# A change to a kernel

A Trainium2 kernel in raw Bass. Each change is traced through the code before it is run; then its result is given, and at the end why.

## The inputs

From the reference program:

~~~python
kernel_name = 'mk_cond_seq_d2_seqx_r2_87fb6e'
~~~

The reference program's inputs, by name, type and shape:

~~~text
x: float32 [8, 512, 512]
cond_2048: float32 [8, 1024]
mask_BxSx1_fk1: float32 [8, 512, 1]
mask_BxS_ik0: int32 [8, 512]
L0_cond_ln_w: float32 [512]
L0_cond_ln_b: float32 [512]
L0_cond_Wq: float32 [512, 512]
L0_cond_bq: float32 [512]
L0_cond_Wk: float32 [512, 512]
L0_cond_bk: float32 [512]
L0_cond_Wv: float32 [512, 512]
L0_cond_bv: float32 [512]
L0_cond_W_emb: float32 [1024, 1024]
L0_cond_b_emb: float32 [1024]
L0_cond_ln2_w: float32 [512]
L0_cond_ln2_b: float32 [512]
L0_cond_W_out: float32 [512, 512]
L0_cond_b_out: float32 [512]
L1_cond_norm_scale: float32 [512]
L1_cond_norm_bias: float32 [512]
L1_cond_Wq: float32 [512, 512]
L1_cond_bq: float32 [512]
L1_cond_Wk: float32 [512, 512]
L1_cond_bk: float32 [512]
L1_cond_Wv: float32 [512, 512]
L1_cond_bv: float32 [512]
L1_cond_film_emb_W: float32 [1024, 1024]
L1_cond_film_emb_b: float32 [1024]
L1_cond_film_norm_scale: float32 [512]
L1_cond_film_norm_bias: float32 [512]
L1_cond_film_out_W: float32 [512, 512]
L1_cond_film_out_b: float32 [512]
~~~

## The kernel

This version passes the check below. Parts that the changes do not touch are left out, as marked.

~~~python
from contextlib import ExitStack
import concourse.bass as bass
from concourse import mybir
P = 128
LAYERS = 2
B, S, D, E = 8, 512, 512, 1024
T = S // P
C = D // P
KE = E // P
UNITS = LAYERS * B
HEADS = (8, 16)
EPS = 1e-5
# ... lines 13 to 15 left out
ONE = 2.0**15
MASK_ADD = 1e6
MASKED_OUT = -3e38
# ... lines 19 to 22 left out
I32 = mybir.dt.int32
# ... lines 24 to 29 left out
LN, V_BOUND = 7, 4
# ... lines 31 to 55 left out
        before, n = order(now)[place]
        if slot(before, n) == slot(name, i):
            return before.rstrip("'"), n, now + OFFSET[before.rstrip("'")] - (before == "O'")
def build(nc, x_d, emb_d, mask0_d, mask1_d, w_d, bias_d, wemb_d, cols_d, ident_d, blocks_d, out_d):
    with ExitStack() as ctx:
        def sb(name, shape, dt):
            return ctx.enter_context(nc.sbuf_tensor("sb_" + name, shape, dt))
        def sem(name):
            return ctx.enter_context(nc.semaphore(name))
# ... lines 65 to 69 left out
        k_or_qt = sb("k_or_qt", [P, C, S], F32)
# ... lines 71 to 73 left out
        kq_hi = sb("kq_hi", [P, C * S], F16)
# ... lines 75 to 78 left out
        att = sb("att", [P, C, P], F32)
# ... lines 80 to 82 left out
        mask_raw = sb("mask_raw", [P, S], F32)
        mask_add = sb("mask_add", [P, S], F32)
        bias_q = sb("bias_q", [P, D], F32)
        bias_v = [sb(f"bias_v{i}", [P, D], F32) for i in range(LAYERS)]
        bias_o = sb("bias_o", [P, D], F32)
# ... lines 88 to 90 left out
        ident = sb("ident", [P, P], F32)
        blocks = sb("blocks", [P, LAYERS, P], F32)
# ... lines 93 to 102 left out
        scale_up = sb("scale_up", [P, LAYERS, 8], F32)
        scale_down = sb("scale_down", [P, LAYERS, 8], F32)
        down_o = sb("down_o", [P, LAYERS], F32)
        mask_scale = sb("mask_scale", [P, 1], F32)
        warm = sb("warm", [P, 1], F32)
        k_max = sb("k_max", [P, C], F32)
        k_top = sb("k_top", [P, C], F32)
# ... lines 110 to 115 stand in the diff
        minus_half = sb("minus_half", [P, T], F32)
        x_stats = sb("x_stats", [P, T, 6], F32)
        x_mean_var = sb("x_mean_var", [P, T, 2], F32)
        x_var = sb("x_var", [P, T], F32)
# ... lines 120 to 130 left out
        att_ps = ctx.enter_context(nc.psum_tensor("att_ps", [P, C, P], F32))
        film_ps = ctx.enter_context(nc.psum_tensor("film_ps", [P, 512], F32))
        def bank(name, i):
            return ring[slot(name, i)][:]
        last_o = [att_ps[:].rearrange("p c n -> p (c n)"), film_ps[:], bank("O", 0), bank("O'", 3)]
        def flat16(buffer):
            return buffer[:].rearrange("p a b -> p (a b)").bitcast(F16)
        def parts(buffer):
            return flat16(buffer)[:, 0:T * D], flat16(buffer)[:, T * D:2 * T * D]
# ... lines 140 to 143 left out
        v_hi, v_lo = (half.rearrange("p (t d) -> p t d", t=T) for half in parts(v_parts))
        k_lo, q_lo = parts(k_or_qt)[0], flat16(tanh)
        v = q = v_or_q
        def xu(b):
            return x[:, bass.ds(b * T, T), :] if not isinstance(b, int) else x[:, b * T:b * T + T, :]
        def xt(b, t):
            return x[:, bass.ds(b * T + t, 1), :].squeeze(1) if not isinstance(b, int) else x[:, b * T + t, :]
        def batch(unit, layer):
            return unit - layer * B
        last_ht_hi, last_ht_lo = xt_hi, xt_lo
        K_, V_, Q_, O_ = range(4)
        HELD = ((0, 1, 2, 3), (4, 0, 1, 2))
# ... lines 156 to 158 left out
        x0_loaded = [sem(f"x0_loaded{t}") for t in range(T)]
        x1_loaded, x_loaded = sem("x1_loaded"), sem("x_loaded")
        emb_loaded = sem("emb_loaded")
        cols_loaded, ident_loaded, tables_loaded = sem("cols_loaded"), sem("ident_loaded"), sem("tables_loaded")
        row_bias_loaded = [sem(f"row_bias_loaded{i}") for i in range(LAYERS)]
        w_loaded = [sem(f"w_loaded{i}") for i in range(4)]
        wemb0_loaded = [sem(f"wemb0_loaded{i}") for i in range(2)]
        wemb_loaded = [sem(f"wemb_loaded{i}") for i in range(2)]
        mask_loaded = sem("mask_loaded")
        bias_o1_loaded, bias_q1_loaded = sem("bias_o1_loaded"), sem("bias_q1_loaded")
        out_stored = sem("out_stored")
        done = {name: sem("pe_" + name) for name, _ in STAGES}
        att_summed = sem("att_summed")
        film_summed = sem("film_summed")
        k_masked, film_read, v_biased = sem("k_masked"), sem("film_read"), sem("v_biased")
        q_biased, xn_ready, x_new = sem("q_biased"), sem("xn_ready"), sem("x_new")
# ... lines 175 to 182 stand in the diff
            sem("kt_hi_ready"), sem("kt_lo_ready"), sem("qt_hi_ready"), sem("qt_lo_ready"))
# ... lines 184 to 189 stand in the diff
            sem("x_stats_ready"), sem("x_mv_ready"), sem("x_var_ready"), sem("x_rstd_ready"), sem("x_affine_ready"))
        y_stats_ready, y_mv_ready, y_var_ready, y_rstd_ready, y_affine_ready = (
            sem("y_stats_ready"), sem("y_mv_ready"), sem("y_var_ready"), sem("y_rstd_ready"), sem("y_affine_ready"))
        q_sum_scaled = sem("q_sum_scaled")
        xh_ready, yh_ready = sem("xh_ready"), sem("yh_ready")
        xt_hi_ready, xt_lo_ready = sem("xt_hi_ready"), sem("xt_lo_ready")
        h_ready, ht_hi_ready, ht_lo_ready, x_biased = sem("h_ready"), sem("ht_hi_ready"), sem("ht_lo_ready"), sem("x_biased")
        w_peak, w_peak_all, w_scale_ready, w_scaled, w_hi_ready = (
            sem("w_peak"), sem("w_peak_all"), sem("w_scale_ready"), sem("w_scaled"), sem("w_hi_ready"))
        w_ready = [sem(f"w_ready{i}") for i in range(LAYERS)]
        film_peak, film_peak_all = sem("film_peak"), sem("film_peak_all")
        ln_peak, ln_peak_all, ln_ready = sem("ln_peak"), sem("ln_peak_all"), sem("ln_ready")
        consts_ready, emb_tanh_ready, emb_ready = sem("consts_ready"), sem("emb_tanh_ready"), sem("emb_ready")
        dve_chain = sem("dve_chain")
        block = ctx.enter_context(nc.Block())
        @block.sync
        def _(sp):
            def load_mask(layer, b):
                src = (mask0_d, mask1_d)[layer]
                row = src[b:b + 1, :] if isinstance(b, int) else src[bass.ds(b, 1), :]
                dst = mask_raw[:] if layer == 0 else mask_raw[:].bitcast(I32)
                sp.dma_start(dst, row.broadcast_to([P, S])).then_inc(mask_loaded, 16)
            def load_w(layer, m):
                if (layer, m) == (0, O_):
                    sp.wait_ge(w_ready[0], K_ + 1)
                elif (layer, m) == (1, K_):
                    sp.wait_ge(w_ready[0], O_ + 1)
                elif (layer, m) == (1, Q_):
                    sp.wait_ge(w_ready[1], K_ + 1)
                elif (layer, m) == (1, O_):
                    sp.wait_ge(w_ready[1], Q_ + 1)
                sp.dma_start(stages[layer][m][:], w_d[layer][m].rearrange("(c p) n -> p c n", p=P)).then_inc(w_loaded[m], 16)
            def load_row(dst, src, loaded):
                sp.dma_start(dst, src.rearrange("(a d) -> a d", a=1).broadcast_to([P, D])).then_inc(loaded, 16)
            def load_wemb0(begin, end):
                sp.dma_start(wemb0[:, :, begin:end], wemb_d[0].rearrange("(k p) n -> p k n", p=P)[:, :, begin:end]
                             ).then_inc(wemb0_loaded[begin > 0], 16)
            def load_wemb1(js):
                for j in js:
                    if j == 0:
                        sp.wait_ge(w_ready[1], V_ + 1)
                    if j >= 2:
                        sp.wait_ge(film_summed, 2 * C + j - 1)
                    sp.dma_start(wemb[:, j % 2], wemb_d[1].rearrange("(k p) n -> p k n", p=P)[:, :, j * P:j * P + P]
                                 ).then_inc(wemb_loaded[j % 2], 16)
            def turn(out, source, ready, value, turned):
                sp.wait_ge(ready, value)
                sp.sem_inc(turn_allowed, 1)
# ... lines 238 to 244 stand in the diff
                else:
                    sp.wait_ge(w_ready[0], V_ + 1)
                if film:
                    load_wemb1((2, 3))
                    load_w(1, O_)
                turn(kt_hi, kq_hi[:], k_hi_ready, 4 * (u + 1), kt_hi_ready)
                if film:
                    load_wemb1((4, 5))
                turn(kt_lo, k_lo, k_lo_ready, 4 * (u + 1), kt_lo_ready)
                if film:
                    load_wemb1((6, 7))
                if isinstance(u, int) and u == B - 1:
                    sp.wait_ge(q_biased, 4 * B)
                    load_row(bias_q[:], bias_d[1][1], bias_q1_loaded)
                sp.wait_ge(kt_hi_ready, 16 * (u + 1))
                sp.wait_ge(kt_lo_ready, 16 * (u + 1))
                turn(qt_hi, kq_hi[:], q_hi_ready, 4 * (u + 1), qt_hi_ready)
                turn(qt_lo, q_lo, q_lo_ready, 4 * (u + 1), qt_lo_ready)
                if back == 1:
                    sp.wait_ge(x_new, 4 * u)
                    store(batch(u - 1, 1))
            def store(b):
                dst = out_d[b] if isinstance(b, int) else out_d[bass.ds(b, 1)].squeeze(0)
                sp.dma_start(dst.rearrange("(t p) d -> p t d", p=P), xu(b)).then_inc(out_stored, 16)
            def load_x(b, loaded):
                sp.dma_start(xu(b), x_d[b].rearrange("(t p) d -> p t d", p=P)).then_inc(loaded, 16)
            for t in range(T):
                sp.dma_start(xt(0, t), x_d[0, t * P:t * P + P, :]).then_inc(x0_loaded[t], 16)
# ... lines 273 to 278 stand in the diff
            sp.dma_start(blocks[:], blocks_d).then_inc(tables_loaded, 16)
            load_w(0, V_)
            load_mask(0, 0)
            load_w(0, Q_)
            for dst, src in zip((bias_v[0], bias_q, bias_o), bias_d[0]):
                load_row(dst[:], src, row_bias_loaded[0])
            load_x(1, x1_loaded)
            load_wemb0(2 * P, 2 * D)
# ... lines 287 to 291 left out
            load_w(1, V_)
            sp.wait_ge(film_summed, 2 * C)
            for b in range(4, B):
                load_x(b, x_loaded)
# ... lines 296 to 302 stand in the diff
            load_wemb1(range(2))
            step(B, 0, 1, film=True)
            for u in range(B + 1, UNITS - 1):
                step(u, 1, 1)
            step(UNITS - 1, 1, None)
            for t in range(T):
                sp.wait_ge(x_new, 4 * (UNITS - 1) + t + 1)
                sp.dma_start(out_d[B - 1, t * P:t * P + P, :], xt(B - 1, t)).then_inc(out_stored, 16)
            sp.wait_ge(out_stored, 16 * (B - 1 + T))
        @block.tensor
        def _(pe):
            def take_bank(name, i, u):
                before = previous_user(name, i, u)
                if before is not None:
                    stage, n, unit = before
                    pe.wait_ge(FREES[stage], 4 * unit + n + 1)
                return bank(name, i)
            def product(out, pairs):
                for n, (lhs, rhs) in enumerate(pairs):
                    last = nc.tensor.matmul(out, lhs, rhs, start=(n == 0), stop=(n == len(pairs) - 1))
                return last
# ... lines 324 to 343 left out
            def turn(name, i, u, source):
                out = take_bank(name, i, u)
                for j in range(4):
                    last = nc.tensor.transpose(out[:, j * P:j * P + P], source(i, j), ident[:])
                last.then_inc(done[name], 1)
# ... lines 349 to 368 left out
            def attend(u):
# ... lines 370 to 372 left out
                for t in range(T):
                    out = take_bank("Y", t, u)
                    for c in range(C):
                        hi, lo = tile(qt_hi, t, c), tile(qt_lo, t, c)
                        last = product(out[:, c * P:c * P + P], [(hi, att_hi[:, c, :]), (hi, att_lo[:, c, :]), (lo, att_hi[:, c, :])])
                    last.then_inc(done["Y"], 1)
            def step(u, front, back, following, first=False):
# ... lines 380 to 398 left out
                if not isinstance(u, int) or u:
                    pe.wait_ge(att_ready, u)
                for c in range(C):
# ... lines 402 to 405 left out
                    last = product(att_ps[:, c, :], split_pairs(*left, *right))
                last.then_inc(att_summed, 1)
# ... lines 408 to 416 left out
            def last_step(u, layer):
                banks = [take_bank("YT", i, u) for i in range(C)]
                for t in range(T):
                    pe.wait_ge(yh_ready, 4 * (u - 1) + t + 1)
                    for i in range(C):
                        turned = nc.tensor.transpose(banks[i][:, t * P:t * P + P], kt_or_y[:, t, i * P:i * P + P], ident[:])
# ... lines 423 to 426 left out
                pe.wait_ge(att_ready, UNITS)
                pe.wait_ge(film_ps_read, LAYERS)
                pe.wait_ge(x_new, 4 * (UNITS - 2) + 3)
                for c in range(C):
# ... lines 431 to 438 left out
                    for i in range(T):
                        s = slice(i * P, i * P + P)
                        last = nc.tensor.matmul(last_o[i], last_ht_lo[:, c, s], hi[:, c, :], start=False, stop=(c == C - 1))
                        if c == C - 1:
# ... lines 443 to 448 stand in the diff
                step(u, 0, 0, 0)
            step(B - 1, 0, 0, 1)
            step(B, 1, 0, 1, first=True)
            for u in range(B + 1, UNITS - 1):
# ... lines 453 to 456 left out
        def _(dve):
            links = [0]
            def link(ins):
                links[0] += 1
                ins.then_inc(dve_chain, 1)
                dve.wait_ge(dve_chain, links[0])
# ... lines 463 to 465 left out
            def power(layer, n):
                at = (slice(None), layer, slice(n, n + 1))
                link(nc.vector.tensor_scalar(scale_down[at].bitcast(I32), peak_all[at].bitcast(I32), EXP_BITS, None, ALU.bitwise_and))
                link(nc.vector.tensor_scalar(scale_up[at].bitcast(I32), scale_down[at].bitcast(I32), EXP_BITS, None, ALU.bitwise_xor))
            def find_peak(layer, m):
                dve.wait_ge(w_loaded[m], 16 * (layer + 1))
                at = peak[:, layer, m:m + 1]
                link(nc.vector.tensor_reduce(at, stages[layer][m][:].rearrange("p c n -> p (c n)"), AX_X, ALU.max,
                                             apply_absolute_value=True))
                nc.vector.tensor_scalar(at, at, TINY, None, ALU.max).then_inc(w_peak, 1)
            def find_scale(layer, m):
                dve.wait_ge(w_peak_all, 4 * layer + m + 1)
                power(layer, m)
                up, down = scale_up[:, layer, m:m + 1], scale_down[:, layer, m:m + 1]
                nc.vector.tensor_scalar(up, up, UP, None, ALU.mult).then_inc(w_scale_ready, 1)
                if m == O_:
                    link(nc.vector.tensor_scalar(down, down, 0.5 / UP, None, ALU.mult))
                else:
# ... lines 484 to 490 stand in the diff
                link(nc.vector.tensor_scalar(v_peak[:], peak_all[:, layer, V_:V_ + 1], float(D), peak_all[:, layer, LN:LN + 1],
                                             ALU.mult, ALU.mult))
                link(nc.vector.tensor_tensor(bound, bound, v_peak[:], ALU.add))
                power(layer, V_BOUND)
                up, down = scale_up[:, layer, V_BOUND:V_BOUND + 1], scale_down[:, layer, V_:V_ + 1]
                link(nc.vector.tensor_scalar(up, up, UP, None, ALU.mult))
                link(nc.vector.tensor_scalar(down, down, up, None, ALU.mult))
                link(nc.vector.tensor_scalar(y_up[:, layer:layer + 1], up, ONE, None, ALU.mult))
                link(nc.vector.tensor_scalar(bias_v[layer][:], bias_v[layer][:], up, None, ALU.mult))
            def split_low(m):
                for c in range(C):
                    dve.wait_ge(w_hi_ready, 4 * m + c + 1)
                    last = nc.vector.scalar_tensor_tensor(out=w_lo[m][:, c, :], in0=stages[0][m][:, c, :],
                                                          scalar=scale_up[:, 0, m:m + 1], in1=w_hi[m][:, c, :],
                                                          op0=ALU.mult, op1=ALU.subtract)
                last.then_inc(w_ready[0], 1)
            def ln_peaks(layer):
                for n, at in ((4, LN_W), (5, LN_B)):
                    link(nc.vector.tensor_reduce(peak[:, layer, n:n + 1], cols[:, layer, at:at + C], AX_X, ALU.max,
                                                 apply_absolute_value=True))
                at = peak[:, layer, LN:LN + 1]
                link(nc.vector.scalar_tensor_tensor(out=at, in0=peak[:, layer, 4:5], scalar=NORM_MAX,
                                                    in1=peak[:, layer, 5:6], op0=ALU.mult, op1=ALU.add))
                nc.vector.tensor_scalar(at, at, TINY, None, ALU.max).then_inc(ln_peak, 1)
            def ln_scales(layer):
                dve.wait_ge(ln_peak_all, layer + 1)
                power(layer, LN)
                up, down = scale_up[:, layer, LN:LN + 1], scale_down[:, layer, LN:LN + 1]
                link(nc.vector.tensor_scalar(up, up, UP, None, ALU.mult))
                link(nc.vector.tensor_scalar(down, down, 0.5 / UP, None, ALU.mult))
                nc.vector.tensor_scalar(ln_now[:, layer, 0, :], cols[:, layer, LN_W:LN_W + C], up, None, ALU.mult).then_inc(ln_ready, 1)
                nc.vector.tensor_scalar(ln_now[:, layer, 1, :], cols[:, layer, LN_B:LN_B + C], up, None, ALU.mult).then_inc(ln_ready, 1)
            def prepare_film(layer):
                wide = lambda at: cols[:, layer, at:at + C].unsqueeze(2).broadcast_to([P, C, B])
                dve.wait_ge(film_summed, 2 * C * (layer + 1))
                ins = nc.vector.tensor_tensor(film_f[:], film_ps[:, 0:2 * C * B].rearrange("p (j b) -> p j b", b=B),
                                              cols[:, layer, B_EMB:B_EMB + 2 * C].unsqueeze(2).broadcast_to([P, 2 * C, B]), ALU.add)
                ins.then_inc(film_ps_read, 1)
# ... lines 529 to 543 left out
                link(nc.vector.tensor_scalar(scale_down[:, layer, 6:7], scale_down[:, layer, 6:7], 0.5 / UP, None, ALU.mult))
                table = lambda kind: film[layer][:, :, kind, :].rearrange("p b c -> p c b")
                up = scale_up[:, layer, 6:7]
                link(nc.vector.tensor_scalar(table(0), film_g[:], 0.5, None, ALU.mult))
                link(nc.vector.tensor_scalar(table(1), film_s[:], 0.5, None, ALU.mult))
                link(nc.vector.tensor_scalar(table(2), film_g[:], 0.5, up, ALU.mult, ALU.mult))
                link(nc.vector.tensor_scalar(table(3), film_s[:], 0.5, up, ALU.mult, ALU.mult))
            def output_scale(layer):
                link(nc.vector.tensor_tensor(down_o[:, layer:layer + 1], scale_down[:, layer, O_:O_ + 1],
                                             scale_down[:, layer, 6:7], ALU.mult))
            def x_statistics(unit, layer):
                b = batch(unit, layer)
                if layer == 1:
                    dve.wait_ge(x_new, 4 * (b + 1))
                for t in range(T):
                    if isinstance(unit, int) and unit == 0:
                        dve.wait_ge(x0_loaded[t], 16)
                    nc.vector.bn_stats(x_stats[:, t, :], xt(b, t)).then_inc(x_stats_ready, 1)
                wait_here(x_stats_ready, 4 * (unit + 1), 4)
                for t in range(T):
                    nc.vector.bn_aggr(x_mean_var[:, t, :], x_stats[:, t, :]).then_inc(x_mv_ready, 1)
                dve.wait_ge(x_mv_ready, 4 * (unit + 1))
                nc.vector.tensor_scalar(x_var[:], x_mean_var[:, :, 1], EPS, None, ALU.add).then_inc(x_var_ready, 1)
            def x_affine(unit):
                dve.wait_ge(x_rstd_ready, unit + 1)
                nc.vector.scalar_tensor_tensor(out=x_add[:], in0=x_mean_var[:, :, 0], scalar=-1.0, in1=x_rstd[:],
                                               op0=ALU.mult, op1=ALU.mult).then_inc(x_affine_ready, 1)
# ... lines 571 to 577 stand in the diff
                        nc.vector.scalar_tensor_tensor(out=xt(b, t), in0=banks[t], scalar=down_o[:, back:back + 1],
                                                       in1=xt(b, t), op0=ALU.mult, op1=ALU.add).then_inc(x_new, 1)
                if back is not None:
                    b = batch(u - 1, back)
                    src = film[back][:, b] if isinstance(b, int) else film[back][:, bass.ds(b, 1)].squeeze(1)
                    nc.vector.tensor_copy(film_now[:], src).then_inc(film_now_ready, 1)
                if prep == 1:
# ... lines 585 to 601 stand in the diff
                    for i in range(C):
                        wait_here(done["K"], 4 * u + i + 1, i)
                        nc.vector.tensor_tensor_reduce(k_or_qt[:, i, :], bank("K", i), mask_add[:],
                                                       scale_down[:, front, K_:K_ + 1], -3.4e38, ALU.add, ALU.max,
                                                       k_max[:, i:i + 1]).then_inc(k_masked, 1)
                    bias_k = cols[:, front, B_K:B_K + C]
                    dve.wait_ge(k_masked, 4 * (u + 1))
                    nc.vector.tensor_tensor(k_top[:], k_max[:], bias_k, ALU.add).then_inc(k_top_ready, 1)
                    dve.wait_ge(k_top_ready, u + 1)
                    nc.vector.tensor_tensor(k_shift[:], bias_k, k_top[:], ALU.subtract).then_inc(k_shift_ready, 1)
                if following is not None:
                    x_statistics(u + 1, following)
                if u_is_first:
# ... lines 615 to 638 stand in the diff
                    for c in range(C):
                        if c == 2 and front is not None:
                            split_k()
                        if front is None:
                            dve.wait_ge(film_read, 4 * (u - 1) + c + 1)
                            link(nc.vector.tensor_scalar(xh_or_h[:, c, :], bank("YT", c), film_now[:, 2, c:c + 1],
                                                         film_now[:, 3, c:c + 1], ALU.mult, ALU.add))
# ... lines 646 to 649 left out
                        nc.vector.scalar_tensor_tensor(out=xh_or_h[:, c, :], in0=tanh[:, c % 2, :], scalar=1.0,
                                                       in1=xh_or_h[:, c, :], op0=ALU.add, op1=ALU.mult).then_inc(h_ready, 1)
# ... lines 652 to 656 left out
                if front is not None:
                    for t in range(T):
                        dve.wait_ge(done["V"], 4 * u + t + 1)
                        nc.vector.scalar_tensor_tensor(out=v[:, t, :], in0=bank("V", t), scalar=scale_down[:, front, V_:V_ + 1],
                                                       in1=bias_v[front][:], op0=ALU.mult, op1=ALU.add).then_inc(v_biased, 1)
                if u_is_first:
                    find_peak(0, O_)
                if following is not None:
# ... lines 665 to 667 left out
                if front is not None:
                    by_head = lambda a: a.rearrange("p (h e) -> p h e", h=heads)
                    wide = lambda a: a.unsqueeze(2).broadcast_to([P, heads, D // heads])
                    def low_q(t):
                        dve.wait_ge(q_hi_ready, 4 * u + t + 1)
                        nc.vector.scalar_tensor_tensor(out=q_lo[:, t * D:t * D + D], in0=q[:, t, :], scalar=ONE,
                                                       in1=kq_hi[:, t * D:t * D + D], op0=ALU.mult, op1=ALU.subtract
                                                       ).then_inc(q_lo_ready, 1)
                    if prep == 2:
                        dve.wait_ge(bias_q1_loaded, 16)
                    for t in range(T):
                        dve.wait_ge(v_lo_ready, 4 * u + t + 1)
                        dve.wait_ge(done["Q"], 4 * u + t + 1)
                        nc.vector.scalar_tensor_tensor(out=q[:, t, :], in0=bank("Q", t), scalar=scale_down[:, front, Q_:Q_ + 1],
                                                       in1=bias_q[:], op0=ALU.mult, op1=ALU.add).then_inc(q_biased, 1)
                        dve.wait_ge(q_biased, 4 * u + t + 1)
                        nc.vector.tensor_reduce(q_max[:, t, 0:heads], by_head(q[:, t, :]), AX_X, ALU.max).then_inc(q_max_ready, 1)
                        dve.wait_ge(q_max_ready, 4 * u + t + 1)
                        nc.vector.tensor_tensor(by_head(q[:, t, :]), by_head(q[:, t, :]), wide(q_max[:, t, 0:heads]),
                                                ALU.subtract).then_inc(q_centred, 1)
                        if t:
# ... lines 689 to 702 stand in the diff
                    dve.wait_ge(q_summed, 4 * (u + 1))
                    nc.vector.tensor_scalar(q_sum[:, :, 0:heads], q_sum[:, :, 0:heads], y_up[:, front:front + 1], None, ALU.mult
                                            ).then_inc(q_sum_scaled, 1)
                    dve.wait_ge(q_sum_scaled, u + 1)
                    nc.vector.reciprocal(q_recip[:, :, 0:heads], q_sum[:, :, 0:heads]).then_inc(q_recip_ready, 1)
                if prep == 1:
                    find_peak(1, V_)
                if prep == 2:
                    prepare_film(1)
                if back is not None and following is not None:
                    residual(range(2), u - 1)
                if prep == 2:
                    find_peak(1, O_)
                if prep == 1:
                    find_scale(1, V_)
                if back is not None and following is not None:
                    residual((2,), u - 1)
                if prep == 2:
                    find_scale(1, O_)
                    output_scale(1)
                if back is not None and following is not None:
                    residual((3,), u - 1)
                if front is not None and following is None:
                    residual(range(T - 1), u - 1)
                if front is not None:
# ... lines 728 to 740 left out
                    nc.vector.tensor_scalar(y_var[:], y_mean_var[:, :, 1], EPS, None, ALU.add).then_inc(y_var_ready, 1)
# ... lines 742 to 748 left out
                if prep == 1:
# ... lines 750 to 755 left out
            x_affine(0)
            ln_scales(0)
            dve.wait_ge(emb_loaded, 16)
            link(nc.vector.tensor_scalar(emb_half[:], emb[:], 0.5, None, ALU.mult))
# ... lines 760 to 765 stand in the diff
            split_low(K_)
            find_peak(0, V_)
            for c in range(C):
                dve.wait_ge(xt_hi_ready, c + 1)
                nc.vector.tensor_tensor(xt_lo[:, c, :], xh_or_h[:, c, :], xt_hi[:, c, :], ALU.subtract).then_inc(xt_lo_ready, 1)
# ... lines 771 to 782 left out
            step(B - 1, 0, 0, 1, prep=1)
            step(B, 1, 0, 1, prep=2)
# ... lines 785 to 789 left out
        def _(act):
            def split_high(layer, m):
# ... lines 792 to 794 left out
                hi, w, up = w_hi[HELD[layer][m]], stages[layer][m], scale_up[:, layer, m:m + 1]
                if layer == 0:
                    for c in range(C):
                        nc.scalar.activation(hi[:, c, :], w[:, c, :], ACT.Copy, scale=up).then_inc(w_hi_ready, 1)
                else:
                    for c in range(C):
                        nc.scalar.activation(w[:, c, :], w[:, c, :], ACT.Copy, scale=up).then_inc(w_scaled, 1)
                    for c in range(C):
                        act.wait_ge(w_scaled, 4 * m + c + 1)
                        nc.scalar.copy(hi[:, c, :], w[:, c, :]).then_inc(w_hi_ready, 1)
            def normalise_x(unit, layer, after_h):
                b = batch(unit, layer)
                act.wait_ge(x_affine_ready, unit + 1)
                if after_h is not None:
                    act.wait_ge(ht_lo_ready, 4 * after_h)
                elif unit:
                    act.wait_ge(xt_lo_ready, 4 * unit)
                for t in range(T):
                    nc.scalar.activation(xh_or_h[:, t, :], xt(b, t), ACT.Identity, bias=x_add[:, t:t + 1],
                                         scale=x_rstd[:, t:t + 1]).then_inc(xh_ready, 1)
            def turned_x(unit, layer):
                act.wait_ge(done["XT"], 4 * (unit + 1))
                for c in range(C):
                    nc.scalar.activation(xh_or_h[:, c, :], bank("XT", c), ACT.Identity, bias=ln_now[:, layer, 1, c:c + 1],
                                         scale=ln_now[:, layer, 0, c:c + 1]).then_inc(xn_ready, 1)
                for c in range(C):
                    act.wait_ge(xn_ready, 4 * unit + c + 1)
                    nc.scalar.copy(xt_hi[:, c, :], xh_or_h[:, c, :]).then_inc(xt_hi_ready, 1)
            def step(u, front, back, following, prep=None):
                def high(c):
                    act.wait_ge(h_ready, 4 * (u - 1) + c + 1)
                    nc.scalar.copy((ht_hi if front is not None else last_ht_hi)[:, c, :], xh_or_h[:, c, :]).then_inc(ht_hi_ready, 1)
                if back is not None:
                    act.wait_ge(y_affine_ready, u)
                    for t in range(T):
                        nc.scalar.activation(kt_or_y[:, t, :], kt_or_y[:, t, :], ACT.Identity, bias=y_add[:, t:t + 1],
                                             scale=y_rstd[:, t:t + 1]).then_inc(yh_ready, 1)
                if prep:
                    split_high(1, K_ if prep == 1 else Q_)
                if front is not None:
                    act.wait_ge(k_shift_ready, u + 1)
                    for i in range(C):
                        nc.scalar.activation(k_or_qt[:, i, :], k_or_qt[:, i, :], ACT.Exp, bias=k_shift[:, i:i + 1],
                                             accum_out=k_sum[:, i:i + 1]).then_inc(k_exp, 1)
# ... lines 839 to 847 stand in the diff
                    act.wait_ge(film_now_ready, u)
                    act.wait_ge(qt_lo_ready, 16 * u)
                    for c in range(C):
                        if c == 2 and front is not None:
# ... lines 852 to 855 left out
                        turned = nc.scalar.activation(tanh[:, c % 2, :], bank("YT", c), ACT.Tanh, bias=film_now[:, 1, c:c + 1],
                                                      scale=film_now[:, 0, c:c + 1])
# ... lines 858 to 860 left out
                                high(c - 1)
                            continue
                        nc.scalar.activation(xh_or_h[:, c, :], bank("YT", c), ACT.Identity, bias=film_now[:, 3, c:c + 1],
                                             scale=film_now[:, 2, c:c + 1]).then_inc(film_read, 1)
# ... lines 865 to 873 stand in the diff
                    for t in range(T):
                        act.wait_ge(q_centred, 4 * u + t + 1)
                        nc.scalar.activation(q[:, t, :], q[:, t, :], ACT.Exp).then_inc(q_exp, 1)
                        if t == 0:
                            act.wait_ge(kt_hi_ready, 16 * (u + 1))
                        act.wait_ge(q_exp, 4 * u + t + 1)
                        nc.scalar.activation(kq_hi[:, t * D:t * D + D], q[:, t, :], ACT.Copy, scale=ONE).then_inc(q_hi_ready, 1)
                    act.wait_ge(att_ready, u + 1)
                    nc.scalar.copy(att_hi[:], att[:]).then_inc(att_hi_ready, 1)
                if following is not None:
                    turned_x(u + 1, following)
                if isinstance(u, int) and u == 0:
                    split_high(0, O_)
                if prep:
                    split_high(1, V_ if prep == 1 else O_)
# ... lines 889 to 891 left out
            nc.scalar.activation(emb_tanh[:], emb[:], ACT.Tanh, scale=0.5).then_inc(emb_tanh_ready, 1)
# ... lines 893 to 902 left out
            step(B - 1, 0, 0, 1, prep=1)
            step(B, 1, 0, 1, prep=2)
# ... lines 905 to 909 left out
        def _(pool):
            def x_power(unit):
                pool.wait_ge(x_var_ready, unit + 1)
# ... lines 913 to 916 left out
            def x_low_part(unit):
                for c in range(C):
                    pool.wait_ge(xt_hi_ready, 4 * unit + c + 1)
                    nc.gpsimd.tensor_tensor(xt_lo[:, c, :], xh_or_h[:, c, :], xt_hi[:, c, :], ALU.subtract).then_inc(xt_lo_ready, 1)
            def v_low_part(u):
                for t in range(T):
                    pool.wait_ge(v_hi_ready, 4 * u + t + 1)
                    nc.gpsimd.tensor_tensor(v_lo[:, t, :], v[:, t, :], v_hi[:, t, :], ALU.subtract).then_inc(v_lo_ready, 1)
            def att_low_part(u):
                pool.wait_ge(att_hi_ready, u + 1)
                nc.gpsimd.tensor_tensor(att_lo[:], att[:], att_hi[:], ALU.subtract).then_inc(att_lo_ready, 1)
# ... lines 928 to 935 stand in the diff
            def split_low(m):
                for c in range(C):
                    pool.wait_ge(w_hi_ready, 4 * (4 + m) + c + 1)
                    last = nc.gpsimd.tensor_tensor(w_lo[HELD[1][m]][:, c, :], stages[1][m][:, c, :], w_hi[HELD[1][m]][:, c, :],
                                                   ALU.subtract)
                last.then_inc(w_ready[1], 1)
            def prepare_ln(layer):
                pool.wait_ge(ln_peak, layer + 1)
                nc.gpsimd.partition_all_reduce(peak_all[:, layer, LN:LN + 1], peak[:, layer, LN:LN + 1], P, RMAX).then_inc(ln_peak_all, 1)
            def prepare_film(layer):
                pool.wait_ge(film_peak, layer + 1)
                nc.gpsimd.partition_all_reduce(peak_all[:, layer, 6:7], peak[:, layer, 6:7], P, RMAX).then_inc(film_peak_all, 1)
            def step(u, front, back, following, prep=None):
                if prep:
# ... lines 950 to 955 stand in the diff
                    hi, lo = (ht_hi, ht_lo) if front is not None else (last_ht_hi, last_ht_lo)
                    for c in range(C):
                        pool.wait_ge(ht_hi_ready, 4 * (u - 1) + c + 1)
                        nc.gpsimd.tensor_tensor(lo[:, c, :], xh_or_h[:, c, :], hi[:, c, :], ALU.subtract
# ... lines 960 to 969 stand in the diff
                    prepare_w(1, V_)
                if prep == 2:
                    prepare_film(1)
                if following is not None:
                    x_low_part(u + 1)
                if prep == 2:
# ... lines 976 to 978 left out
                if prep:
                    split_low(V_ if prep == 1 else O_)
            pool.wait_ge(consts_ready, 1)
            x_power(0)
            prepare_ln(0)
# ... lines 984 to 996 stand in the diff
            prepare_film(0)
            for u in range(1, B - 1):
                step(u, 0, 0, 0)
            step(B - 1, 0, 0, 1, prep=1)
            step(B, 1, 0, 1, prep=2)
# ... lines 1002 to 1013 left out
def kernel(**inputs):
# ... lines 1015 to 1021 left out
    mask0 = a["mask_BxSx1_fk1"].reshape(B, S)
# ... lines 1023 to 1042 left out
~~~

## The check

Each version is built for the chip and then run in the instruction-level simulator with its race detector on. The run must end, and the outputs must be finite and agree with the reference within bounds. A version can fail by a data race, a semaphore race, a deadlock, NaN or inf, wrong values, a read of memory that it has not written, or a refusal by the build. The simulator fills memory that was never written with NaN and refuses most reads of bytes that still belong to an earlier tile. The race detector takes semaphore waits and drains, with what follows from them, as order. Queue order serves between TensorE's matmuls and transposes, except in the row-tile case below; on another engine it does not order a compute instruction's write after an earlier compute instruction's read, whatever the distance. It also counts as data races, when nothing orders them, two engines on one PSUM bank and 32-partition quadrant, reads included; two matmuls from different row tiles of one tiling mode into one bank and quadrant; and two Pool instructions in which different Q7 cores both read or both write the same 16 partitions, the cores being counted from each operand's start partition. A wait on an engine's compute instruction covers its earlier compute instructions. Most reads of SBUF or PSUM bytes last written under another tensor's name are refused, padding included.

## Change 1, to the kernel above

~~~diff
--- before.py
+++ after.py
@@ -110,6 +110,9 @@
         k_shift = sb("k_shift", [P, C], F32)
         k_sum = sb("k_sum", [P, C], F32)
         k_recip = sb("k_recip", [P, C], F32)
+        mask_rows = sb("mask_rows", [B * T, P], F32)
+        mask_cols = sb("mask_cols", [P, B * T], F32)
+        mask_now = sb("mask_now", [P, T], F32)
         q_max = sb("q_max", [P, T, max(HEADS)], F32)
         q_sum = sb("q_sum", [P, T, max(HEADS)], F32)
         q_recip = sb("q_recip", [P, T, max(HEADS)], F32)
@@ -175,8 +178,9 @@
         y_ready = sem("y_ready")
         FREES = {"K": k_masked, "YT": film_read, "V": v_biased, "Q": q_biased, "XT": xn_ready, "O": x_new, "Y": y_ready}
         att_ready, film_ps_read = sem("att_ready"), sem("film_ps_read")
-        mask_ready, mask_factor_ready, film_now_ready = sem("mask_ready"), sem("mask_factor_ready"), sem("film_now_ready")
-        k_normed = sem("k_normed")
+        mask_ready, mask_now_ready, film_now_ready = sem("mask_ready"), sem("mask_now_ready"), sem("film_now_ready")
+        mask_scale_ready, mask_cols_ready, v_masked = sem("mask_scale_ready"), sem("mask_cols_ready"), sem("v_masked")
+        mask_rows_loaded, mask_turned = sem("mask_rows_loaded"), sem("mask_turned")
         turn_allowed = sem("turn_allowed")
         k_hi_ready, k_lo_ready, q_hi_ready, q_lo_ready = sem("k_hi_ready"), sem("k_lo_ready"), sem("q_hi_ready"), sem("q_lo_ready")
         kt_hi_ready, kt_lo_ready, qt_hi_ready, qt_lo_ready = (
@@ -184,6 +188,7 @@
         v_hi_ready, v_lo_ready = sem("v_hi_ready"), sem("v_lo_ready")
         att_hi_ready, att_lo_ready = sem("att_hi_ready"), sem("att_lo_ready")
         k_top_ready, k_shift_ready, k_exp, k_recip_ready = sem("k_top_ready"), sem("k_shift_ready"), sem("k_exp"), sem("k_recip_ready")
+        k_sum_scaled = sem("k_sum_scaled")
         q_max_ready, q_centred, q_exp, q_summed, q_recip_ready = (
             sem("q_max_ready"), sem("q_centred"), sem("q_exp"), sem("q_summed"), sem("q_recip_ready"))
         x_stats_ready, x_mv_ready, x_var_ready, x_rstd_ready, x_affine_ready = (
@@ -238,7 +243,7 @@
                 sp.dma_start_transpose(out.rearrange("p (n m) -> p n m", m=P), source).then_inc(turned, 16)
             def step(u, back, following, film=False):
                 if following is not None:
-                    sp.wait_ge(k_normed, 4 * (u + 1))
+                    sp.wait_ge(mask_ready, u + 1)
                     load_mask(following, batch(u + 1, following))
                 if back is not None:
                     sp.wait_ge(done["YT"], 4 * u)
@@ -273,6 +278,7 @@
                 if t == 1:
                     sp.dma_start(cols[:], cols_d).then_inc(cols_loaded, 16)
             sp.dma_start(ident[:], ident_d).then_inc(ident_loaded, 16)
+            sp.dma_start(mask_rows[:], mask0_d.rearrange("b (t p) -> (b t) p", p=P)).then_inc(mask_rows_loaded, 16)
             sp.dma_start(emb[:], emb_d).then_inc(emb_loaded, 16)
             load_w(0, K_)
             load_wemb0(0, 2 * P)
@@ -296,7 +302,7 @@
             load_w(1, K_)
             for u in range(1, B - 1):
                 step(u, 0, 0)
-            sp.wait_ge(x_biased, B)
+            sp.wait_ge(x_biased, 4 * B)
             load_row(bias_o[:], bias_d[1][2], bias_o1_loaded)
             step(B - 1, 0, 1)
             load_w(1, Q_)
@@ -443,6 +449,8 @@
                             last.then_inc(done["O"], 1)
             pe.wait_ge(ident_loaded, 16)
             turn_x(-1)
+            pe.wait_ge(mask_rows_loaded, 16)
+            nc.tensor.transpose(film_ps[:, 256:256 + B * T], mask_rows[:], ident[0:B * T, 0:B * T]).then_inc(mask_turned, 1)
             sum_film(0, (0, 1))
             step(0, 0, None, 0, first=True)
             for u in range(1, B - 1):
@@ -484,7 +492,8 @@
                     link(nc.vector.tensor_scalar(down, down, 0.5 / UP, scale_down[:, layer, LN:LN + 1], ALU.mult, ALU.mult))
                 if layer == 0 and m == K_:
                     dve.wait_ge(w_scale_ready, 1)
-                    link(nc.vector.tensor_scalar(mask_scale[:], up, scale_up[:, layer, LN:LN + 1], MASK_ADD, ALU.mult, ALU.mult))
+                    nc.vector.tensor_scalar(mask_scale[:], up, scale_up[:, layer, LN:LN + 1], MASK_ADD, ALU.mult, ALU.mult
+                                            ).then_inc(mask_scale_ready, 1)
             def v_scales(layer):
                 bound = peak_all[:, layer, V_BOUND:V_BOUND + 1]
                 link(nc.vector.tensor_reduce(bound, bias_v[layer][:], AX_X, ALU.max, apply_absolute_value=True))
@@ -571,7 +580,7 @@
             def step(u, front, back, following, prep=None):
                 u_is_first = isinstance(u, int) and u == 0
                 def residual(tiles, unit, banks=[bank("O", t) for t in range(T)]):
-                    dve.wait_ge(x_biased, unit + 1)
+                    dve.wait_ge(x_biased, 4 * (unit + 1))
                     b = batch(unit, back)
                     for t in tiles:
                         dve.wait_ge(done["O"], 4 * unit + t + 1)
@@ -585,17 +594,6 @@
                     find_peak(1, K_)
                 if front is not None:
                     heads = HEADS[front]
-                    dve.wait_ge(mask_loaded, 16 * (u + 1))
-                    if front == 0:
-                        nc.vector.tensor_scalar(mask_add[:], mask_raw[:], 1.0, mask_scale[:], ALU.subtract, ALU.mult
-                                                ).then_inc(mask_ready, 1)
-                        nc.vector.tensor_scalar(mask_raw[:], mask_raw[:], ONE, None, ALU.mult).then_inc(mask_factor_ready, 1)
-                    else:
-                        mask_int = mask_raw[:].bitcast(I32)
-                        nc.vector.tensor_scalar(mask_add[:], mask_int, 1.0, MASKED_OUT, ALU.is_equal, ALU.mult
-                                                ).then_inc(mask_ready, 1)
-                        nc.vector.tensor_scalar(mask_raw[:], mask_int, 1.0, ONE, ALU.not_equal, ALU.mult
-                                                ).then_inc(mask_factor_ready, 1)
                     if prep:
                         find_scale(1, K_ if prep == 1 else Q_)
                     dve.wait_ge(mask_ready, u + 1)
@@ -615,24 +613,18 @@
                     ln_peaks(1)
                 if front is not None:
                     dve.wait_ge(k_exp, 4 * (u + 1))
+                    nc.vector.tensor_scalar(k_sum[:], k_sum[:], 1 / ONE, None, ALU.mult).then_inc(k_sum_scaled, 1)
+                    dve.wait_ge(k_sum_scaled, u + 1)
                     nc.vector.reciprocal(k_recip[:], k_sum[:]).then_inc(k_recip_ready, 1)
+                def split_k():
                     dve.wait_ge(k_recip_ready, u + 1)
-                    dve.wait_ge(mask_factor_ready, u + 1)
-                    for i in range(C):
-                        if front == 0:
-                            ins = nc.vector.tensor_tensor(k_or_qt[:, i, :], k_or_qt[:, i, :], mask_raw[:], ALU.mult)
-                        else:
-                            ins = nc.vector.scalar_tensor_tensor(out=k_or_qt[:, i, :], in0=k_or_qt[:, i, :],
-                                                                 scalar=k_recip[:, i:i + 1], in1=mask_raw[:],
-                                                                 op0=ALU.mult, op1=ALU.mult)
-                        ins.then_inc(k_normed, 1)
-                def split_k():
                     for i in range(C):
                         dve.wait_ge(k_hi_ready, 4 * u + i + 1)
                         if i:
                             dve.wait_ge(k_lo_ready, 4 * u + i)
-                        nc.vector.tensor_tensor(k_lo[:, i * S:i * S + S], k_or_qt[:, i, :], kq_hi[:, i * S:i * S + S], ALU.subtract
-                                                ).then_inc(k_lo_ready, 1)
+                        nc.vector.scalar_tensor_tensor(out=k_lo[:, i * S:i * S + S], in0=k_or_qt[:, i, :],
+                                                       scalar=k_recip[:, i:i + 1], in1=kq_hi[:, i * S:i * S + S],
+                                                       op0=ALU.mult, op1=ALU.subtract).then_inc(k_lo_ready, 1)
                 if back is None:
                     split_k()
                 if back is not None:
@@ -689,14 +681,8 @@
                             low_q(t - 1)
                 if front is not None:
                     dve.wait_ge(att_summed, u + 1)
-                    if front == 0:
-                        for c in range(C):
-                            last = nc.vector.scalar_tensor_tensor(out=att[:, c, :], in0=att_ps[:, c, :],
-                                                                  scalar=k_recip[:, c:c + 1], in1=blocks[:, 0, :],
-                                                                  op0=ALU.mult, op1=ALU.mult)
-                    else:
-                        last = nc.vector.tensor_tensor(att[:], att_ps[:], blocks[:, 1:2, :].broadcast_to([P, C, P]), ALU.mult)
-                    last.then_inc(att_ready, 1)
+                    nc.vector.tensor_tensor(att[:], att_ps[:], blocks[:, front:front + 1, :].broadcast_to([P, C, P]), ALU.mult
+                                            ).then_inc(att_ready, 1)
                     low_q(T - 1)
                     for t in range(T):
                         nc.vector.tensor_reduce(q_sum[:, t, 0:heads], by_head(q[:, t, :]), AX_X, ALU.add).then_inc(q_summed, 1)
@@ -760,6 +746,8 @@
             dve.wait_ge(emb_tanh_ready, 1)
             nc.vector.scalar_tensor_tensor(out=emb[:], in0=emb_tanh[:], scalar=1.0, in1=emb_half[:], op0=ALU.add, op1=ALU.mult
                                            ).then_inc(emb_ready, 1)
+            dve.wait_ge(mask_turned, 1)
+            nc.vector.tensor_copy(mask_cols[:], film_ps[:, 256:256 + B * T]).then_inc(mask_cols_ready, 1)
             find_peak(0, K_)
             dve.wait_ge(tables_loaded, 16)
             find_scale(0, K_)
@@ -839,9 +827,10 @@
                 def high_k():
                     if not isinstance(u, int) or u:
                         act.wait_ge(qt_hi_ready, 16 * u)
+                    act.wait_ge(k_recip_ready, u + 1)
                     for i in range(C):
-                        act.wait_ge(k_normed, 4 * u + i + 1)
-                        nc.scalar.copy(kq_hi[:, i * S:i * S + S], k_or_qt[:, i, :]).then_inc(k_hi_ready, 1)
+                        nc.scalar.activation(kq_hi[:, i * S:i * S + S], k_or_qt[:, i, :], ACT.Copy, scale=k_recip[:, i:i + 1]
+                                             ).then_inc(k_hi_ready, 1)
                 if back is None:
                     high_k()
                 if back is not None:
@@ -865,9 +854,20 @@
                     for c in range(C) if front is not None else (C - 1,):
                         high(c)
                 if front is not None:
-                    for t in range(T):
-                        act.wait_ge(v_biased, 4 * u + t + 1)
-                        nc.scalar.copy(v_hi[:, t, :], v[:, t, :]).then_inc(v_hi_ready, 1)
+                    if front == 0:
+                        act.wait_ge(mask_now_ready, u + 1)
+                        for t in range(T):
+                            act.wait_ge(v_biased, 4 * u + t + 1)
+                            nc.scalar.activation(v[:, t, :], v[:, t, :], ACT.Copy, scale=mask_now[:, t:t + 1]).then_inc(v_masked, 1)
+                            if t:
+                                act.wait_ge(v_masked, 4 * u + t)
+                                nc.scalar.copy(v_hi[:, t - 1, :], v[:, t - 1, :]).then_inc(v_hi_ready, 1)
+                        act.wait_ge(v_masked, 4 * (u + 1))
+                        nc.scalar.copy(v_hi[:, T - 1, :], v[:, T - 1, :]).then_inc(v_hi_ready, 1)
+                    else:
+                        for t in range(T):
+                            act.wait_ge(v_biased, 4 * u + t + 1)
+                            nc.scalar.copy(v_hi[:, t, :], v[:, t, :]).then_inc(v_hi_ready, 1)
                 if following is not None:
                     normalise_x(u + 1, following, u if back is not None else None)
                 if front is not None:
@@ -928,8 +928,23 @@
             def add_bias(unit, layer):
                 b = batch(unit, layer)
                 pool.wait_ge(xh_ready, 4 * (unit + 1))
-                nc.gpsimd.tensor_tensor(xu(b), xu(b), bias_o[:].unsqueeze(1).broadcast_to([P, T, D]), ALU.add
-                                        ).then_inc(x_biased, 1)
+                for t in range(T):
+                    nc.gpsimd.tensor_tensor(xt(b, t), xt(b, t), bias_o[:], ALU.add).then_inc(x_biased, 1)
+            def prepare_mask(unit, layer):
+                pool.wait_ge(mask_loaded, 16 * (unit + 1))
+                if not isinstance(unit, int) or unit:
+                    pool.wait_ge(k_masked, 4 * unit)
+                if layer == 0:
+                    nc.gpsimd.tensor_scalar(mask_add[:], mask_raw[:], 1.0, mask_scale[:], ALU.subtract, ALU.mult
+                                            ).then_inc(mask_ready, 1)
+                    if not isinstance(unit, int) or unit:
+                        pool.wait_ge(v_masked, 4 * unit)
+                    at = unit * T
+                    cols_now = mask_cols[:, at:at + T] if isinstance(unit, int) else mask_cols[:, bass.ds(at, T)]
+                    nc.gpsimd.tensor_copy(mask_now[:], cols_now).then_inc(mask_now_ready, 1)
+                else:
+                    nc.gpsimd.tensor_scalar(mask_add[:], mask_raw[:].bitcast(I32), 1.0, MASKED_OUT, ALU.is_equal, ALU.mult
+                                            ).then_inc(mask_ready, 1)
             def prepare_w(layer, m):
                 pool.wait_ge(w_peak, 4 * layer + m + 1)
                 nc.gpsimd.partition_all_reduce(peak_all[:, layer, m:m + 1], peak[:, layer, m:m + 1], P, RMAX).then_inc(w_peak_all, 1)
@@ -950,6 +965,10 @@
                     prepare_w(1, K_ if prep == 1 else Q_)
                 if prep:
                     split_low(K_ if prep == 1 else Q_)
+                if prep == 2:
+                    pool.wait_ge(bias_o1_loaded, 16)
+                if front is not None:
+                    add_bias(u, front)
                 if following is not None:
                     x_power(u + 1)
                 if back is not None:
@@ -960,10 +979,8 @@
                                                 ).then_inc(ht_lo_ready, 1)
                 if front is not None:
                     v_low_part(u)
-                if prep == 1:
-                    pool.wait_ge(bias_o1_loaded, 16)
                 if following is not None:
-                    add_bias(u + 1, following)
+                    prepare_mask(u + 1, following)
                 if front is not None:
                     att_low_part(u)
                 if prep == 1:
@@ -984,13 +1001,16 @@
             prepare_w(0, K_)
             prepare_w(0, V_)
             prepare_w(0, Q_)
+            pool.wait_ge(mask_scale_ready, 1)
+            pool.wait_ge(mask_cols_ready, 1)
+            prepare_mask(0, 0)
             x_power(1)
             pool.wait_ge(row_bias_loaded[0], 48)
             add_bias(0, 0)
             prepare_ln(1)
             v_low_part(0)
             prepare_w(0, O_)
-            add_bias(1, 0)
+            prepare_mask(1, 0)
             att_low_part(0)
             x_low_part(1)
             y_power(0)
~~~

### Trace

1. Hunks in order.
 - Buffers: adds `mask_rows` [32,128], `mask_cols` [128,32], `mask_now` [128,4].
 - Semaphores: drops `mask_factor_ready` and `k_normed`; adds `mask_now_ready`, `mask_scale_ready`, `mask_cols_ready`, `v_masked`, `mask_rows_loaded`, `mask_turned`, `k_sum_scaled`.
 - SP: the mask load waits on `mask_ready`; a `mask_rows` load is added; the `bias_o` reload waits for `x_biased` 4*B.
 - PE: a transpose into `film_ps[:, 256:288]` before `sum_film(0, (0, 1))`.
 - DVE: `mask_scale` gets its own increment; residual counts by 4; mask work and K normalisation go; `k_sum` is scaled; `split_k` multiplies by `k_recip`; `att` is one multiply; a copy `film_ps` -> `mask_cols` is added.
 - ACT: `high_k` scales by `k_recip`; in layer 0, v is masked in place.
 - Pool: `add_bias` per tile at the start of its step; new `prepare_mask`.

2. Mask load. Is `mask_raw` free when overwritten? Its only reader is now Pool's `tensor_scalar` to `mask_add`, which increments `mask_ready`. For u=0, SP waits 1 and loads unit 1; Pool waits `mask_loaded` 32. For u=7 it waits 8 and loads layer 1's row, bitcast. The wait `sp.wait_ge(mask_ready, u + 1)` closes it.

3. `mask_rows`. `mask0` is [8,512], so `"b (t p) -> (b t) p"` gives [32,128], matching the tile. Row b*4+t becomes column b*4+t after the transpose, and `at = unit * T` picks columns 0..3 for unit 0 and 28..31 for unit 7. The operands are fp32: [32,128] in, a 32x32 identity, [128,32] out. All legal, and written before reading through `mask_rows_loaded` and `ident_loaded`.

4. `x_biased`. Units 0..7 give 32 = 4*B. `add_bias(7, 0)` now sits in Pool's step 7, behind `split_low(K_)`. Does that need anything from SP's `step(B - 1, ...)`, which stands behind this wait? It needs `w_hi_ready` from ACT's `split_high(1, K_)`, which follows the step's `y_affine_ready` wait (unit 6's work) and DVE's `find_scale(1, K_)`; `load_w(1, K_)` was issued before SP's loop. The printed lines show no cycle. In step 8, `pool.wait_ge(bias_o1_loaded, 16)` precedes `add_bias(8, 1)`. Unit 0 is added in the prologue, unit 1 in step 1, so none is counted twice. The residual for unit u-1 waits 4*u, which includes all its tiles.

5. The PSUM bank. `film_ps` is [128,512] fp32, 2048 bytes a partition: one bank. Columns 256:288 share it with the film sums, which `prepare_film` reads from `film_ps[:, 0:2 * C * B]`, that is 0:64. PE issues:
 `nc.tensor.transpose(film_ps[:, 256:256 + B * T], ...).then_inc(mask_turned, 1)`
 `sum_film(0, (0, 1))`
 DVE issues:
 `dve.wait_ge(mask_turned, 1)`
 `nc.vector.tensor_copy(mask_cols[:], film_ps[:, 256:256 + B * T]).then_inc(mask_cols_ready, 1)`
 The copy is ordered after the transpose. Question: what orders the copy against the film matmuls that follow the transpose on PE?

6. `mask_cols_ready` is waited on in one printed place, Pool's prologue. The body of `sum_film` is left out, but the diff does not touch it, so it cannot wait on this new semaphore. The input it evidently needs from DVE is `emb`, whose increment `emb_ready` stands immediately before `dve.wait_ge(mask_turned, 1)`. A wait on `emb_ready` therefore covers DVE work up to the `emb` multiply and not the copy. Its weights come by `load_wemb0(0, 2 * P)`, issued on SP with no printed wait on DVE.

7. Can another edge close it? PE's printed calls between the transpose and `sum_film` contain no wait. `turn_x(-1)` comes before the transpose. `film_ps_read` is incremented only in `prepare_film`, after the sums. So after `mask_turned`, PE may start the film matmuls, writing columns in 0:64 on all four quadrants, while DVE reads columns 256:288 of the same bank. The Trainium skill's PSUM page says that a TensorE write and a VectorE read of one bank and quadrant collide even on disjoint columns. The columns being disjoint therefore does not help, and the check counts this as a data race. An unseen older wait on later DVE work inside `sum_film` is the only escape; none is printed.

8. Do the matmuls damage the mask? A `first_mm` clears bits, not data, so the values in 256:288 survive. The trouble is the simultaneous access, not an overwrite.

9. K. `k_sum` is multiplied by 1/ONE, waited for, then inverted: `k_recip` = ONE/sum, and `k*k_recip` is at most 32768, inside fp16. Formerly layer 0 put ONE in through the mask and 1/sum at `att`; the product is the same. `high_k` waits `k_recip_ready`, behind DVE's `k_exp` wait, which also covers ACT's own exps. `k_lo` i=1 overwrites part of chunk 0 only after `k_lo_ready` 4u+1; i=2 and 3 write chunk 1, already read.

10. Rewriting `k_recip` at u+1: ACT's reads precede the awaited `k_exp`. DVE's last `split_k` read is ordered by `k_lo_ready` -> SP's `turn(kt_lo, ...)` -> PE -> `dve.wait_ge(att_summed, u + 1)`. Closed.

11. V mask. Masking rows of v by m[s] equals masking columns of k. `v_masked` is 4 per layer-0 unit; `v_hi` tile 0 waits 4u+1, the last 4(u+1). Pool rewrites `mask_now` only after `v_masked` 4*unit, and `mask_add` only after `k_masked` 4*unit. Layer 1 needs no factor, since masked exps are already zero.

12. Prologue on Pool: `prepare_mask(0, 0)` follows `prepare_w(0, Q_)`, which needs `find_peak(0, Q_)` before DVE's step 0 mask wait. That call is in left-out lines; no cycle is shown. Pool operands are SBUF only.

13. Weighing. Arithmetic, counts and the remaining buffer reuse hold on the printed lines. The riskiest new access is the DVE copy from `film_ps`, and no printed wait orders it against the next PE writes into that bank; `emb_ready` comes one instruction too early. The forecast is a PSUM bank conflict in the prologue, with some doubt left by the unseen body of `sum_film`.

Verdict before the run: it fails with a data race (chance of passing: 23 in 100).

### Result

The version failed with a data race.

~~~text
PsumBankConflict: PSUM bank conflict (core 0): DVE READ(film_ps) and the earlier PE WRITE(film_ps) both use PSUM bank 7, partitions 0-31, and nothing orders them: the earlier instruction is PE instruction #27 and engine DVE is only synchronized with PE instructions through #17.
Prior Instruction I-434 :  PE Matmult out=[dt.float32@film_ps_set+8:[[512, 128], [1, 8]]] in=[dt.float32@sb_emb_set+8:[[64, 128], [1, 8]], dt.float32@sb_x_set+9344:[[16384, 128], [1, 128]]] start_tensor_calc=False stop_tensor_calc=False tile_size=(128, 128) tile_position=(0, 0) 
Current Instruction I-6365 : DVE TensorCopy wait:S[mask_turned]>=1 out=[dt.float32@sb_mask_cols_set:[[32, 128], [1, 32]]] in=[dt.float32@film_ps_set+256:[[512, 128], [1, 32]]]  update:S[mask_cols_ready]++1
~~~

## Trying a fix

Steps 5 to 7 found it: DVE's `mask_cols` copy (I-6365) reads `film_ps` in bank 7, synchronized with PE only through #17, while PE's film matmul #27 (I-434) writes there. PE must wait for `mask_cols_ready` before `sum_film(0, (0, 1))`, the first printed film sum.

~~~diff
--- before.py
+++ after.py
@@ -452,4 +452,5 @@
             pe.wait_ge(mask_rows_loaded, 16)
             nc.tensor.transpose(film_ps[:, 256:256 + B * T], mask_rows[:], ident[0:B * T, 0:B * T]).then_inc(mask_turned, 1)
+            pe.wait_ge(mask_cols_ready, 1)
             sum_film(0, (0, 1))
             step(0, 0, None, 0, first=True)
~~~

The copy increments `mask_cols_ready` once, so waiting for 1 puts every later film matmul after its read. No printed cycle arises: the transpose precedes the new wait, and DVE reaches the copy through `x_affine(0)`, `ln_scales(0)` and the `emb` work, which show no need of film sums. The remaining risk is a second fault in the moved mask work or in left-out prologue lines, hidden so far; a pass is likelier. Chance of passing: 77 in 100.

The patched version passed the check.

The run confirms that the bank conflict is gone and shows no second fault in the moved mask work; the patched version was not run on a chip. The wait cures the fault: PE's film matmuls start after the copy's read. Copying before the `emb` multiply would be another cure if `sum_film` waits for `emb_ready`; its body is left out, so the printed lines do not settle that.

## Why change 1 failed

The deciding rule is in the check and on the Trainium skill's PSUM page: accesses by two engines to one bank and quadrant must be ordered, whatever the columns. Before the change, DVE's printed read of the film bank in `prepare_film` waited for `film_summed`, after the sums. A chip would be exposed too: the page measures this pairing raising `PSUM_COLLISION`, with wrong reads, when the accesses overlap.

The trace in hindsight. Steps 5 to 7 decided it, and they hold. Step 6 inferred from left-out lines that `sum_film` reads `emb`; the message confirms it, since the matmul takes `sb_emb_set`. The result also settles step 7's doubt: no hidden wait in `sum_film` covered the copy.

Step 10's PE link and step 12's `find_peak(0, Q_)` rested on left-out lines. The patched version keeps both places unchanged and passes, so in the simulator neither fails.

To carry over. When a change borrows spare columns of a PSUM bank for staging, check that every other engine's access to that bank on the same quadrants, reads included and whatever the columns, is ordered before or after the new access, directly or through other waits. A wait on a semaphore raised just before the read does not by itself cover the read.
